# Reordering the GpSimd steady loop: variance and root split apart, GELU product moved one trip later

A Trainium2 kernel in raw Bass, reviewed for correctness before it was run.

## The reference

~~~python
import numpy as np
import jax
import jax.numpy as jnp
def _softmax(x, axis=-1):
    return jax.nn.softmax(x, axis=axis)
def _gelu(x):
    return jax.nn.gelu(x, approximate=True)
def _silu(x):
    return jax.nn.silu(x)
def _sigmoid(x):
    return jax.nn.sigmoid(x)
def _layernorm(x, axis=-1, eps=1e-05):
    m = jnp.mean(x, axis=axis, keepdims=True)
    v = jnp.var(x, axis=axis, keepdims=True)
    return (x - m) / jnp.sqrt(v + eps)
def _scatter_add(tgt, idx, src, axis=0):
    return tgt.at[idx].add(src)
def _segment_sum(src, seg, n):
    return jax.ops.segment_sum(src, seg, n)
kernel_name = 'mk_xattn_ffn_d1_seqx_r4_ac5f2b'
def setup_inputs(seed: int=0):
    np.random.seed(seed)
    _w = jnp.asarray
    def _rec_inputs():
        import jax
        import jax.numpy as jnp
        _rk = jax.random.key(seed)
        x = -0.0002928 + 1 * jax.random.normal(jax.random.fold_in(_rk, 1), (128, 128, 256), jnp.float32)
        _lenS = 128 - jax.random.randint(jax.random.fold_in(_rk, 7), (128,), 0, max(1, 128 // 4) + 1, jnp.int32)
        _lenS2 = 128 - jax.random.randint(jax.random.fold_in(_rk, 8), (128,), 0, max(1, 128 // 4) + 1, jnp.int32)
        _ctx_1024P = jax.random.normal(jax.random.fold_in(_rk, 11), (128, 16, 256), jnp.float32)
        _ctx_1024c = jax.random.dirichlet(jax.random.fold_in(_rk, 511), 0.3 * jnp.ones((16,), jnp.float32), (128, 128))
        _ctx_1024t = jnp.einsum('bsk,bkd->bsd', _ctx_1024c, _ctx_1024P)
        _ctx_1024t = _ctx_1024t * jax.lax.rsqrt(jnp.mean(jnp.square(_ctx_1024t)) + 1e-12) * 0.953939
        ctx_1024 = -1.39393e-06 + 0.999914 * (_ctx_1024t + 0.3 * jax.random.normal(jax.random.fold_in(_rk, 611), (128, 128, 256), jnp.float32))
        return (x, ctx_1024)
    x, ctx_1024 = _rec_inputs()
    def _L0_xattn_setup():
        import jax, jax.numpy as jnp
        import numpy as np
        import math
        B, T, E, H = (2, 512, 256, 16)
        D = E // H
        key = jax.random.key(seed)
        ks = jax.random.split(key, 8)
        s = 1.0 / math.sqrt(E)
        return {'input': jax.random.normal(ks[0], (B, T, E), jnp.float32), 'encoded_features': jax.random.normal(ks[1], (B, T, E), jnp.float32), 'Wq': jax.random.normal(ks[2], (E, E), jnp.float32) * s, 'bq': jnp.zeros((E,), jnp.float32), 'Wkv': jax.random.normal(ks[3], (E, 2 * E), jnp.float32) * s, 'bkv': jnp.zeros((2 * E,), jnp.float32), 'Wo': jax.random.normal(ks[4], (E, E), jnp.float32) * s, 'bo': jnp.zeros((E,), jnp.float32)}
    _L0_xattn_all = _L0_xattn_setup()
    _L0_xattn_in = {k: v for k, v in _L0_xattn_all.items() if k in ('Wq', 'bq', 'Wkv', 'bkv', 'Wo', 'bo')}
    del _L0_xattn_all
    def _L0_ffn_setup():
        import jax, jax.numpy as jnp
        import numpy as np
        CAPACITY_RATIO = 0.75
        key = jax.random.key(seed)
        k1, k2, k3 = jax.random.split(key, 3)
        B, L, D = (4, 2048, 256)
        x = jax.random.normal(k1, (B, L, D), dtype=jnp.float32)
        w_router = jax.random.normal(k2, (D,), dtype=jnp.float32) * 0.02
        w_block = jax.random.normal(k3, (D, D), dtype=jnp.float32) * 0.02
        return {'x': x, 'w_router': w_router, 'w_block': w_block}
    _L0_ffn_all = _L0_ffn_setup()
    _L0_ffn_in = {k: v for k, v in _L0_ffn_all.items() if k in ('w_router', 'w_block')}
    del _L0_ffn_all
    return {'x': x, 'ctx_1024': ctx_1024, 'L0_xattn_Wq': _L0_xattn_in['Wq'], 'L0_xattn_bq': _L0_xattn_in['bq'], 'L0_xattn_Wkv': _L0_xattn_in['Wkv'], 'L0_xattn_bkv': _L0_xattn_in['bkv'], 'L0_xattn_Wo': _L0_xattn_in['Wo'], 'L0_xattn_bo': _L0_xattn_in['bo'], 'L0_ffn_w_router': _L0_ffn_in['w_router'], 'L0_ffn_w_block': _L0_ffn_in['w_block']}
def reference(x, ctx_1024, L0_xattn_Wq, L0_xattn_bq, L0_xattn_Wkv, L0_xattn_bkv, L0_xattn_Wo, L0_xattn_bo, L0_ffn_w_router, L0_ffn_w_block):
    import jax
    import jax.numpy as jnp
    def _L0_xattn_ref(input, encoded_features, Wq, bq, Wkv, bkv, Wo, bo):
        import jax, jax.numpy as jnp
        import numpy as np
        import math
        B, T, E, H = (2, 512, 256, 16)
        D = E // H
        b, tq, _ = input.shape
        tk = encoded_features.shape[1]
        q = (input @ Wq + bq).reshape(b, tq, H, D).transpose(0, 2, 1, 3)
        kv = (encoded_features @ Wkv + bkv).reshape(b, tk, 2, H, D).transpose(2, 0, 3, 1, 4)
        k, v = (kv[0], kv[1])
        scores = jnp.einsum('bhqd,bhkd->bhqk', q, k) / math.sqrt(D)
        attn = jax.nn.softmax(scores, axis=2)
        out = jnp.einsum('bhqk,bhkd->bhqd', attn, v)
        out = out.transpose(0, 2, 1, 3).reshape(b, tq, H * D)
        return out @ Wo + bo
    def _L0_ffn_ref(x, w_router, w_block):
        import jax, jax.numpy as jnp
        import numpy as np
        CAPACITY_RATIO = 0.75
        B, L, D = x.shape
        k = max(1, int(L * CAPACITY_RATIO))
        scores = jnp.einsum('bld,d->bl', x, w_router)
        _, top_idx = jax.lax.top_k(scores, k)
        selected = jnp.take_along_axis(x, top_idx[:, :, None], axis=1)
        processed = jax.nn.gelu(jnp.einsum('bkd,de->bke', selected, w_block))
        batch_idx = jnp.arange(B)[:, None]
        out = x.at[batch_idx, top_idx].set(processed)
        return out
    x = x + _L0_xattn_ref(_layernorm(x, axis=-1), ctx_1024, L0_xattn_Wq, L0_xattn_bq, L0_xattn_Wkv, L0_xattn_bkv, L0_xattn_Wo, L0_xattn_bo)
    x = x + _L0_ffn_ref(_layernorm(x, axis=-1), L0_ffn_w_router, L0_ffn_w_block)
    return x
_drawn_inputs = setup_inputs
def setup_inputs(seed=0):
    import zlib
    import numpy as np
    out = dict(_drawn_inputs(seed))
    spreads = {'L0_xattn_bq': (0.0, 0.1), 'L0_xattn_bkv': (0.0, 0.1), 'L0_xattn_bo': (0.0, 0.1)}
    factors = {}
    for name, (base, spread) in spreads.items():
        noise = np.random.default_rng([zlib.crc32(name.encode()), seed]).standard_normal(out[name].shape)
        drawn = base * np.exp(spread * noise) if base else spread * noise
        out[name] = jnp.asarray(drawn.astype(out[name].dtype))
    for name, factor in factors.items():
        out[name] = (out[name] * factor).astype(out[name].dtype)
    return out
~~~

## The kernel before

This version passed the check below.

Parts that the change does not touch are left out, as marked.

~~~python
import math
from contextlib import ExitStack
import concourse.bass as bass
from concourse import mybir
def cross_attention_routed_ffn(
    nc: bass.Bass,
    x: bass.AP,
    ctx_in: bass.AP,
    w_q: bass.AP,
    b_q: bass.AP,
    w_kv: bass.AP,
    b_kv: bass.AP,
    w_o: bass.AP,
    b_o: bass.AP,
    w_router: bass.AP,
    w_block: bass.AP,
    out: bass.AP,
):
    f32 = mybir.dt.float32
    f32r = mybir.dt.float32r
    ALU = mybir.AluOpType
    ACT = mybir.ActivationFunctionType
    AX = mybir.AxisListType
    B, T, E = x.shape
    H = 16
    D = E // H
    P = 128
    C = E // P
    J = 4
    KEEP = int(T * 0.75)
    DROP = T - KEEP
    EPS = 1e-5
    LOWEST = -3.4028234663852886e38
    SCALE = 1.0 / D ** 0.5
    assert T == P and E == C * P and B % 16 == 0 and DROP % 8 == 0
    GROUP = 8
    R = 16
    CUBIC = 0.044715
    SLOPE = (2.0 / math.pi) ** 0.5
    ZW = E + 2
    ctx = ExitStack()
    with ctx:
        def sb(name, shape, dt=f32):
            return ctx.enter_context(nc.sbuf_tensor(name, shape, dt))
        def sem(name):
            return ctx.enter_context(nc.semaphore(name))
# ... lines 47 to 107 left out
        ps_s = ctx.enter_context(nc.psum_tensor("ps_s", [P, J + 1, C, 2, T], f32))
        ps_t = ctx.enter_context(nc.psum_tensor("ps_t", [P, 512], f32))
        ps_a = ctx.enter_context(nc.psum_tensor("ps_a", [P, 512], f32))
        ps_q = ctx.enter_context(nc.psum_tensor("ps_q", [P, 512], f32))
# ... lines 112 to 192 left out
        U_ON_ACT = tuple(range(B - 13, B - 8)) + tuple(range(B - 5, B))
        SQUARE_ON_ACT, GELU_ON_DVE = B - 5, B - 7
# ... lines 195 to 197 left out
        def _(sp):
# ... lines 199 to 215 left out
            def queries_even_odd(b):
                if b % 2 == 0 and b >= 2 and has(b):
# ... lines 218 to 223 left out
                    for par in range(2):
                        for j in range(J):
                            rows = slice(32 * j + D * par, 32 * j + D * par + D)
                            sp.dma_start(q_eo[rows, n, par, :, :, :], q_raw[rows, n, :, :, :]).then_inc(q_eo_in[n], 16)
            load_x(0)
# ... lines 229 to 253 left out
        def _(pe):
# ... lines 255 to 287 left out
            def scores(b):
# ... lines 289 to 296 left out
                for c in range(C):
                    for j in range(J):
                        rows = slice(32 * j, 32 * j + 32)
                        mm = nc.tensor.matmul(ps_s[:, bank(b, j), c, :, :], k_sb[rows, r2, c, h * T:(h + 1) * T],
                                              q_eo[rows, r2, :, c, h, :], start=True, stop=True)
# ... lines 302 to 621 left out
        def _(dve):
# ... lines 623 to 692 left out
            def inputs_low(b):
                if has(b):
                    n, h = (b // 2) % 4, b % 2
                    dve.wait_ge(t_hi_ready, upto(b))
                    part = (slice(None), n, slice(None), slice(None), slice(h * T, (h + 1) * T))
                    nc.vector.tensor_tensor(t_lo[part].rearrange("p k c t -> p (k c) t"),
                                            inputs_bank(b)[:, :].rearrange("p (n t) -> p n t", t=T),
# ... lines 700 to 708 left out
                    nc.vector.tensor_tensor(q_raw[:, (b // 2) % 2, :, :, :].rearrange("p c b t -> p c (b t)"),
                                            ps_q[:, :].rearrange("p (c t) -> p c t", c=C),
                                            bq_sb[:, :].rearrange("p (c a) -> p c a", a=1).to_broadcast([P, C, 2 * T]),
                                            ALU.add).then_inc(q_raw_ready, 2)
            def keys(b, settled=False):
                if b % 2 == 0 and has(b):
                    dve.wait_ge(k_mm, upto(b + 1))
                    if has(b - 4) and not settled:
                        dve.wait_ge(s_mm[J - 1], upto(b - 3))
                    if b == 0:
                        dve.wait_ge(qk_bias_in, 32)
                    nc.vector.tensor_tensor(k_sb[:, (b // 2) % 2, :, :],
                                            keys_bank(b)[:, :].rearrange("p (c t) -> p c t", c=C),
                                            bk_sb[:, :].rearrange("p (c a) -> p c a", a=1).to_broadcast([P, C, 2 * T]),
                                            ALU.add).then_inc(k_ready, 2)
            def values_and_bias(b, settled=False):
                if has(b):
                    dve.wait_ge(v_mm, upto(b))
                    if b == 0:
                        dve.wait_ge(vo_bias_in, 32)
                    if has(b - 2) and not settled:
                        dve.wait_ge(v_pad_ready, upto(b - 2))
                    nc.vector.tensor_tensor(v_sb[:, b % 2, :], ps_v, bv_sb[:, :], ALU.add).then_inc(v_ready, 1)
            def product_scaled(b, settled=False):
                if has(b):
                    dve.wait_ge(z_mm, upto(b))
                    if not settled:
                        dve.wait_ge(rstd2_ready, upto(b))
                    if b % 2 == 0 and has(b - R):
                        dve.wait_ge(stored[pair(b)], landed(b - R))
                    if b == 0:
                        dve.wait_ge(w_lo_ready["v"], 1)
                    nc.vector.tensor_scalar(z_sb[:, b % R, :], ps_z, rstd2[:, b % R:b % R + 1], None,
                                            ALU.mult).then_inc(z_ready, 1)
            def gelu_product(b):
                dve.wait_ge(tanh_ready, upto(b))
                nc.vector.scalar_tensor_tensor(z_sb[:, b % R, 0:E], g_sb[:, b % 4, :], 1.0, z_sb[:, b % R, 0:E],
                                               ALU.add, ALU.mult).then_inc(gelu_dve_ready, 1)
            def router(b, step):
                if b % GROUP or not has(b):
                    return
                if step == 0:
                    dve.wait_ge(score_mm, upto(b + 7))
                    nc.vector.tensor_scalar(cand[:, :], ps_cand[:, ::-1], -1.0, None, ALU.mult).then_inc(cand_ready, 8)
                elif step <= 8:
                    rnd, replace = divmod(step - 1, 2)
                    if replace:
                        dve.wait_ge(top_found, b + 2 * rnd + 2)
                        nc.vector.match_replace(cand[:, :], top8[:, :], cand[:, :], LOWEST).then_inc(top_dropped, 2)
                    else:
                        if rnd == 0:
                            dve.wait_ge(cand_ready, b + 8)
                        else:
                            dve.wait_ge(top_dropped, b + 2 * rnd)
                        nc.vector.max(top8[:, :], cand[:, :]).then_inc(top_found, 2)
                elif step == 9:
                    dve.wait_ge(top_dropped, b + 8)
                    if has(b - 1):
                        dve.wait_ge(keep_mm, b)
                    nc.vector.tensor_scalar(keep_row[0:GROUP, ::-1], cand[:, :], LOWEST, None, ALU.is_gt).then_inc(keep_row_ready, 8)
                elif step == 10:
                    dve.wait_ge(keep_mm, b + 8)
                    dve.wait_ge(rstd2_ready, b + 8)
                    g, r = (b // GROUP) % 2, b % R
                    nc.vector.scalar_tensor_tensor(drop_rstd[:, g, :], ps_keep[:, 0:GROUP], -1.0, rstd2[:, r:r + GROUP], ALU.add, ALU.mult)
                    nc.vector.tensor_scalar(half_keep[:, g, :], ps_keep[:, 0:GROUP], 0.5, None, ALU.mult).then_inc(keep_col_ready, 8)
            def final(b, settled=False):
                if has(b):
                    if b in U_ON_ACT:
                        dve.wait_ge(u_act_ready, u_on_act(b))
                    else:
                        dve.wait_ge(u_ready, b + 1 - u_on_act(b))
                    if settled:
                        pass
                    elif b < GELU_ON_DVE:
                        dve.wait_ge(gelu_ready, upto(b))
                    else:
                        dve.wait_ge(gelu_dve_ready, b - GELU_ON_DVE + 1)
                    k, r = b % GROUP, b % R
                    nc.vector.scalar_tensor_tensor(z_sb[:, r, 0:E], z_sb[:, r, 0:E], half_keep[:, (b // GROUP) % 2, k:k + 1],
                                                   x1_sb[:, r, :], ALU.mult, ALU.add).then_inc(final_ready, 1)
            even_odd_mask()
            stats1_of_pair(0)
            weights_low("q")
            stats1_of_pair(2)
            weights_low("k")
            inputs_low(0)
            inputs_low(1)
            query_bias()
            stats1_of_pair(4)
            inputs_low(2)
            nc.vector.memset(v_pad[:, :, :, :, :], 0.0).then_inc(v_pad_zero, 1)
            keys(0)
            inputs_low(3)
            for j in (3, 2, 1, 0):
                maxima(0, j)
            queries(2)
            weights_low("v")
            inputs_low(4)
            inverse_sums_23(0)
            keys(2)
            stats1_of_pair(6)
            maxima(1, 3)
            maxima(1, 2)
            centre_block_weights()
            inverse_sums_01(0)
            maxima(1, 1)
            inputs_low(5)
            values_and_bias(0)
            maxima(1, 0)
            inputs_low(6)
            inverse_sums_23(1)
            stats1_of_pair(8)
            queries(4)
            for s in range(2, B):
                sure = 20 <= s < B - 1
                x1_low(s - 4)
                if s == 3:
                    block_weights_low()
                router(s - 13, 2)
                router(s - 14, 4)
                router(s - 15, 6)
                router(s - 16, 8)
                maxima(s, 3)
                maxima(s, 2)
                router(s - 16, 9)
                values_and_bias(s - 1, sure)
                inputs_low(s + 5)
                inverse_sums_01(s - 1)
                maxima(s, 1)
                queries(s + 3, sure)
                router(s - 16, 10)
                router(s - 12, 0)
                keys(s + 2, sure)
                residual(s - 2, sure)
                maxima(s, 0)
                if s == B - 1:
                    values_and_bias(B - 1)
                router(s - 12, 1)
                router(s - 13, 3)
                router(s - 14, 5)
                router(s - 15, 7)
                inverse_sums_23(s)
                final(s - 16, sure)
                stats2_of_pair(s - 3)
                if s >= 4:
                    stats1_of_pair(s + 10)
                product_scaled(s - 4, sure)
                if s < 4:
                    stats1_of_pair(2 * s + 6)
            router(B - 16, 8)
            x1_low(B - 4)
            router(B - 16, 9)
            inverse_sums_01(B - 1)
            router(B - 16, 10)
            x1_low(B - 3)
            product_scaled(B - 4)
            gelu_product(B - 7)
            residual(B - 2)
            stats2_of_one(B - 2)
            aggregate2_of_one(B - 2)
            final(B - 16)
            final(B - 15)
            x1_low(B - 2)
            gelu_product(B - 6)
            residual(B - 1)
            stats2_of_one(B - 1)
            aggregate2_of_one(B - 1)
            product_scaled(B - 3)
            x1_low(B - 1)
            final(B - 14)
            gelu_product(B - 5)
            product_scaled(B - 2)
            final(B - 13)
            final(B - 12)
            gelu_product(B - 4)
            product_scaled(B - 1)
            final(B - 11)
            for step in range(9):
                router(B - 8, step)
            router(B - 8, 9)
            gelu_product(B - 3)
            router(B - 8, 10)
            gelu_product(B - 2)
            gelu_product(B - 1)
            final(B - 10)
            final(B - 9)
            for b in range(B - 8, B):
                final(b)
        @block.gpsimd
        def _(pool):
            nc.gpsimd.memset(ident[:, :], 0.0).then_inc(mask_step, 1)
            nc.gpsimd.memset(keep_row[:, :], 0.0).then_inc(mask_step, 1)
            nc.gpsimd.memset(minus_half[:, :], -0.5).then_inc(mask_step, 1)
            nc.gpsimd.memset(w_z_sb[:, :, E + 1:E + 2], 0.0).then_inc(mask_step, 1)
            nc.gpsimd.memset(minus_mean[:, :], -1.0 / E).then_inc(mask_step, 1)
            pool.wait_ge(mask_step, 5)
            nc.gpsimd.affine_select(out=ident[:, :], in_=ident[:, :], compare_op=ALU.not_equal, fill=1.0, base=0,
                                    pattern=[[-1, P]], channel_multiplier=1).then_inc(const_ready, 1)
            nc.gpsimd.memset(q_eo[:, 1, :, :, :, :], 0.0).then_inc(q_eo_zero, 1)
            def rstd1_of_pair(b):
                if b % 2 == 0 and has(b):
                    r = slice(b % R, b % R + 2)
                    pool.wait_ge(st1_ready, upto(b + 1))
                    nc.gpsimd.tensor_scalar(ve1[:, r], m2_1[:, r], 1.0 / E, EPS, ALU.mult, ALU.add).then_inc(ve1_ready, 2)
                    nc.gpsimd.tensor_scalar(neg_m1[:, r], mean1[:, r], -1.0, None, ALU.mult)
                    pool.wait_ge(ve1_ready, upto(b + 1))
                    nc.gpsimd.tensor_tensor(rstd1[:, r], ve1[:, r], minus_half[:, :], ALU.pow).then_inc(rstd1_ready, 2)
            def normalise(b, settled=False):
                if has(b):
                    r = b % R
                    pool.wait_ge(rstd1_ready, upto(b))
                    if has(b - 4) and not settled:
                        pool.wait_ge(t_mm, upto(b - 4))
                    nc.gpsimd.tensor_scalar(xhat[:, b % 4, :], x_sb[:, r, :], neg_m1[:, r:r + 1], rstd1[:, r:r + 1],
                                            ALU.add, ALU.mult).then_inc(xhat_ready, 1)
            def input_and_bias(b):
                if has(b):
                    pool.wait_ge(xhat_ready, upto(b))
                    if b == 0:
                        pool.wait_ge(vo_bias_in, 32)
                    nc.gpsimd.tensor_tensor(x_sb[:, b % R, :], x_sb[:, b % R, :], bo_sb[:, :],
                                            ALU.add).then_inc(xb_ready, 1)
            def values_over_sums(b, settled=False):
                if has(b):
                    pool.wait_ge(recip_ready, upto(b))
                    if not settled:
                        pool.wait_ge(v_ready, upto(b))
                    if has(b - 2) and not settled:
                        pool.wait_ge(a_mm, upto(b - 2))
                    nc.gpsimd.tensor_tensor(v_pad[:, b % 2, :, 0:3:2, :],
                                            v_sb[:, b % 2, :].rearrange("p (g q d) -> p g q d", q=2, d=D),
                                            recip[:, b % 4, :].rearrange("p (g q a) -> p g q a", q=2, a=1)
                                            .to_broadcast([P, H // 2, 2, D]),
                                            ALU.mult).then_inc(v_pad_ready, 1)
            def rstd2_of_pair(b):
                if b % 2 == 0 and has(b):
                    r = slice(b % R, b % R + 2)
                    pool.wait_ge(st2_ready, upto(b + 1))
                    nc.gpsimd.tensor_scalar(ve2[:, r], m2_2[:, r], 1.0 / E, EPS, ALU.mult, ALU.add).then_inc(ve2_ready, 2)
                    pool.wait_ge(ve2_ready, upto(b + 1))
                    nc.gpsimd.tensor_tensor(rstd2[:, r], ve2[:, r], minus_half[:, :], ALU.pow).then_inc(rstd2_ready, 2)
            def rstd2_of_one(b):
                pool.wait_ge(mean_var_one_ready, b - (B - 2) + 1)
                nc.gpsimd.tensor_scalar(ve2[:, b % R:b % R + 1], m2_2[:, b % R:b % R + 1], 1.0, EPS,
                                        ALU.mult, ALU.add).then_inc(ve2_ready, 1)
                pool.wait_ge(ve2_ready, upto(b))
                nc.gpsimd.tensor_tensor(rstd2[:, b % R:b % R + 1], ve2[:, b % R:b % R + 1], minus_half[:, 0:1],
                                        ALU.pow).then_inc(rstd2_ready, 1)
            def gelu_square(b, settled=False):
                if has(b):
                    pool.wait_ge(z_ready, upto(b))
                    if has(b - 4) and not settled:
                        pool.wait_ge(gelu_ready, upto(b - 4))
                    nc.gpsimd.tensor_tensor(g_sb[:, b % 4, :], z_sb[:, b % R, 0:E], z_sb[:, b % R, 0:E],
                                            ALU.mult).then_inc(square_ready, 1)
            def gelu_factor(b):
                if has(b):
                    if b < SQUARE_ON_ACT:
                        pool.wait_ge(square_ready, upto(b))
                    else:
                        pool.wait_ge(square_act_ready, b - SQUARE_ON_ACT + 1)
                    nc.gpsimd.tensor_scalar(g_sb[:, b % 4, :], g_sb[:, b % 4, :], CUBIC, 1.0,
                                            ALU.mult, ALU.add).then_inc(factor_ready, 1)
            def gelu_cubic(b):
                if has(b):
                    pool.wait_ge(factor_ready, upto(b))
                    nc.gpsimd.tensor_tensor(g_sb[:, b % 4, :], g_sb[:, b % 4, :], z_sb[:, b % R, 0:E],
                                            ALU.mult).then_inc(cubic_ready, 1)
            def gelu_sum(b):
                if has(b):
                    pool.wait_ge(tanh_ready, upto(b))
                    nc.gpsimd.tensor_scalar(g_sb[:, b % 4, :], g_sb[:, b % 4, :], 1.0, 1.0,
                                            ALU.add, ALU.mult).then_inc(gelu_sum_ready, 1)
            def gelu_product(b):
                if has(b):
                    pool.wait_ge(gelu_sum_ready, upto(b))
                    nc.gpsimd.tensor_tensor(z_sb[:, b % R, 0:E], g_sb[:, b % 4, :], z_sb[:, b % R, 0:E],
                                            ALU.mult).then_inc(gelu_ready, 1)
            def scale_and_shift(b):
                if b % GROUP == 0 and has(b):
                    g, r = (b // GROUP) % 2, b % R
                    pool.wait_ge(keep_col_ready, upto(b + 7))
                    nc.gpsimd.tensor_tensor(beta[:, g, :], drop_rstd[:, g, :], mean2[:, r:r + GROUP], ALU.mult)
                    nc.gpsimd.tensor_scalar(alpha[:, g, :], drop_rstd[:, g, :], -1.0, 1.0, ALU.mult, ALU.add).then_inc(beta_ready, 8)
            def unprocessed(b, settled=False):
                if has(b):
                    g, k, r = (b // GROUP) % 2, b % GROUP, b % R
                    pool.wait_ge(beta_ready, upto(b))
                    if not settled:
                        pool.wait_ge(xt_mm, upto(b))
                    nc.gpsimd.tensor_scalar(x1_sb[:, r, :], x1_sb[:, r, :], alpha[:, g, k:k + 1], beta[:, g, k:k + 1],
                                            ALU.mult, ALU.add).then_inc(u_ready, 1)
            rstd1_of_pair(0)
            normalise(0)
            normalise(1)
            rstd1_of_pair(2)
            normalise(2)
            normalise(3)
            rstd1_of_pair(4)
            normalise(4)
            normalise(5)
            input_and_bias(0)
            input_and_bias(1)
            rstd1_of_pair(6)
            normalise(6)
            normalise(7)
            input_and_bias(2)
            input_and_bias(3)
            pool.wait_ge(v_pad_zero, 1)
            values_over_sums(0)
            rstd1_of_pair(8)
            for s in range(2, 4):
                values_over_sums(s - 1)
                normalise(s + 6)
                input_and_bias(2 * s)
                input_and_bias(2 * s + 1)
                rstd1_of_pair(2 * s + 6)
            normalise(10)
            for s in range(4, B):
                sure = 20 <= s < B - 1
                normalise(s + 7, sure)
                rstd1_of_pair(s + 9)
                rstd2_of_pair(s - 4)
                gelu_square(s - 5, sure)
                values_over_sums(s - 1, sure)
                scale_and_shift(s - 16)
                unprocessed(s - 16, sure)
                gelu_factor(s - 5)
                gelu_sum(s - 7)
                input_and_bias(s + 4)
                gelu_cubic(s - 5)
                gelu_product(s - 7)
            rstd2_of_pair(B - 4)
            gelu_factor(B - 5)
            scale_and_shift(B - 16)
            values_over_sums(B - 1)
            gelu_cubic(B - 5)
            unprocessed(B - 16)
            unprocessed(B - 15)
            rstd2_of_one(B - 2)
            gelu_factor(B - 4)
            gelu_cubic(B - 4)
            unprocessed(B - 14)
            rstd2_of_one(B - 1)
            gelu_factor(B - 3)
            gelu_cubic(B - 3)
            gelu_factor(B - 2)
            gelu_cubic(B - 2)
            gelu_factor(B - 1)
            gelu_cubic(B - 1)
            scale_and_shift(B - 8)
            for b in range(B - 8, B - 5):
                unprocessed(b)
_INS = ["x", "ctx_1024", "L0_xattn_Wq", "L0_xattn_bq", "L0_xattn_Wkv", "L0_xattn_bkv", "L0_xattn_Wo", "L0_xattn_bo",
        "L0_ffn_w_router", "L0_ffn_w_block"]
def kernel(**inputs):
    import numpy as _np
    import concourse.bacc as _bacc
    from concourse import mybir as _mybir
    from concourse.bass_utils import run_bass_kernel_spmd as _run
    nc = _bacc.Bacc("TRN2", target_bir_lowering=False, num_devices=1)
    arrays, args = {}, []
    for name in _INS:
        a = _np.ascontiguousarray(inputs[name])
        arrays[f"in_{name}"] = a
        args.append(nc.dram_tensor(f"in_{name}", a.shape, _mybir.dt.from_np(a.dtype), kind="ExternalInput").ap())
    shape = inputs["x"].shape
    args.append(nc.dram_tensor("out", shape, _mybir.dt.float32, kind="ExternalOutput").ap())
    cross_attention_routed_ffn(nc, *args)
    r = _run(nc, [arrays], core_ids=[0])
    return r.results[0]["out"]
~~~

## The change

The GpSimd queue often waits for its own previous instruction: the power step for the variance step, the GELU product for the GELU sum. The change splits `rstd1_of_pair` and `rstd2_of_pair` into a variance half and a root half, and places `values_over_sums` between them. It also moves `input_and_bias` forward and runs `gelu_product` for batch `s - 8`, so its sum was finished in the trip before. The arithmetic is unchanged and the last product is issued after the loop.

~~~diff
--- before.py
+++ after.py
@@ -905,13 +905,16 @@
             pool.wait_ge(mask_step, 5)
             nc.gpsimd.affine_select(out=ident[:, :], in_=ident[:, :], compare_op=ALU.not_equal, fill=1.0, base=0,
                                     pattern=[[-1, P]], channel_multiplier=1).then_inc(const_ready, 1)
             nc.gpsimd.memset(q_eo[:, 1, :, :, :, :], 0.0).then_inc(q_eo_zero, 1)
-            def rstd1_of_pair(b):
+            def variance1_of_pair(b):
                 if b % 2 == 0 and has(b):
                     r = slice(b % R, b % R + 2)
                     pool.wait_ge(st1_ready, upto(b + 1))
                     nc.gpsimd.tensor_scalar(ve1[:, r], m2_1[:, r], 1.0 / E, EPS, ALU.mult, ALU.add).then_inc(ve1_ready, 2)
+            def root1_of_pair(b):
+                if b % 2 == 0 and has(b):
+                    r = slice(b % R, b % R + 2)
                     nc.gpsimd.tensor_scalar(neg_m1[:, r], mean1[:, r], -1.0, None, ALU.mult)
                     pool.wait_ge(ve1_ready, upto(b + 1))
                     nc.gpsimd.tensor_tensor(rstd1[:, r], ve1[:, r], minus_half[:, :], ALU.pow).then_inc(rstd1_ready, 2)
             def normalise(b, settled=False):
@@ -940,13 +943,19 @@
                                             v_sb[:, b % 2, :].rearrange("p (g q d) -> p g q d", q=2, d=D),
                                             recip[:, b % 4, :].rearrange("p (g q a) -> p g q a", q=2, a=1)
                                             .to_broadcast([P, H // 2, 2, D]),
                                             ALU.mult).then_inc(v_pad_ready, 1)
-            def rstd2_of_pair(b):
+            def rstd1_of_pair(b):
+                variance1_of_pair(b)
+                root1_of_pair(b)
+            def variance2_of_pair(b):
                 if b % 2 == 0 and has(b):
                     r = slice(b % R, b % R + 2)
                     pool.wait_ge(st2_ready, upto(b + 1))
                     nc.gpsimd.tensor_scalar(ve2[:, r], m2_2[:, r], 1.0 / E, EPS, ALU.mult, ALU.add).then_inc(ve2_ready, 2)
+            def root2_of_pair(b):
+                if b % 2 == 0 and has(b):
+                    r = slice(b % R, b % R + 2)
                     pool.wait_ge(ve2_ready, upto(b + 1))
                     nc.gpsimd.tensor_tensor(rstd2[:, r], ve2[:, r], minus_half[:, :], ALU.pow).then_inc(rstd2_ready, 2)
             def rstd2_of_one(b):
                 pool.wait_ge(mean_var_one_ready, b - (B - 2) + 1)
@@ -1027,20 +1036,24 @@
             normalise(10)
             for s in range(4, B):
                 sure = 20 <= s < B - 1
                 normalise(s + 7, sure)
-                rstd1_of_pair(s + 9)
-                rstd2_of_pair(s - 4)
                 gelu_square(s - 5, sure)
+                variance1_of_pair(s + 9)
+                variance2_of_pair(s - 4)
                 values_over_sums(s - 1, sure)
+                root1_of_pair(s + 9)
+                root2_of_pair(s - 4)
                 scale_and_shift(s - 16)
                 unprocessed(s - 16, sure)
+                input_and_bias(s + 4)
                 gelu_factor(s - 5)
+                gelu_product(s - 8)
                 gelu_sum(s - 7)
-                input_and_bias(s + 4)
                 gelu_cubic(s - 5)
-                gelu_product(s - 7)
-            rstd2_of_pair(B - 4)
+            gelu_product(B - 8)
+            variance2_of_pair(B - 4)
+            root2_of_pair(B - 4)
             gelu_factor(B - 5)
             scale_and_shift(B - 16)
             values_over_sums(B - 1)
             gelu_cubic(B - 5)
~~~

## The check

The check is the build for the chip, then a run in the instruction-level simulator with its race detector on. The run must end, and the outputs must be finite and agree with the reference within bounds. The ways it can end:

A. it passes
B. a data race: two accesses to the same memory (SBUF, PSUM or DRAM) that nothing orders, a PSUM bank conflict among them
C. a semaphore race: a wait that different increments can meet, or an increment or clear that is not ordered with a wait and can change what the wait sees
D. deadlock or hang: instructions wait on each other for ever, whether the build finds the cycle, the simulator stops, or the run times out
E. NaN or inf turns up in an output or on the way
F. wrong values: finite, but they differ from the reference by more than the check allows
G. a read of memory that was never written or still holds another tile's data, or an access out of bounds
H. the build refuses the kernel: no space, an operand or instruction that the hardware rules do not allow, or a check of the builder such as low-precision accumulation
I. the chip stops the program with an error

## The review, before the run

B is 128, `g_sb` has 4 slots, and z, x and the statistics have R = 16. In trips 20 to 126 `sure` drops the second wait of several steps. Each dropped wait must therefore follow from another chain, and moving instructions can break such a chain.

**Coverage and counts.** `gelu_product(s - 8)` covers 0 to 119 in the loop, and `gelu_product(B - 8)` adds 120. DVE takes over at 121 (`GELU_ON_DVE = B - 7`). `gelu_sum(s - 7)` still ends at 120. Every semaphore keeps its total and its producers.

**Variance and root.** `variance1_of_pair` waits `st1_ready`, and the `neg_m1` read of `mean1` follows it on the same queue. The power step keeps its `ve1_ready` or `ve2_ready` wait. `rstd1` for pair s+9 is first used in trip s+2. Safe.

**`rstd2` to DVE.** `product_scaled(s - 4, sure)` drops `rstd2_ready`. Earlier in the same DVE trip, `final(s - 16)` waits `u_ready` from `unprocessed(s - 16)`. `root2_of_pair(s - 4)` still precedes that instruction on GpSimd. Safe.

**`final(s - 16, sure)` without `gelu_ready`.** The product for s-16 now runs in trip s-8, far ahead of `u_ready(s - 16)`. Safe.

**`v_sb`, `v_pad`, `xhat`.** `values_over_sums` stays ahead of `unprocessed`. Its `recip_ready` wait also orders the next trip's `normalise`. Safe.

**`input_and_bias(s + 4)`.** It keeps the `xhat_ready` wait that protects `x_sb` from its own queue's `normalise`. Safe.

**Deadlock.** `root2_of_pair(s - 4)` now sits behind `recip_ready(s - 1)`, which DVE gives in the middle of trip s. DVE needs `rstd2` only at the end of trip s. `gelu_product(s - 8)` needs a sum from the previous trip. No cycle is visible.

**`g_sb` slot reuse, the least trusted place.** `gelu_square(s - 5, sure)` overwrites the slot last read by `gelu_product(s - 9)`. The guard `pool.wait_ge(gelu_ready, upto(b - 4))` is skipped when settled, which leaves only `z_ready(s - 5)`.

Take s = 40. `gelu_square(35)` writes slot 3, and `gelu_product(31)` reads slot 3.

- Before: product 31 was the last instruction of GpSimd trip 38. In trip 39 `unprocessed(23)` raised `u_ready`. DVE's `final(23)` waited for it in trip 39, and `product_scaled(35)` later in that trip raised `z_ready`. Square 35 waited for that, so the skipped wait was implied.
- After: product 31 runs in trip 39, behind both `unprocessed(23)` and `gelu_factor(34)`. `u_ready(23)` says nothing about it.

Between product 31 and square 35 the queue holds `gelu_sum(32)`, `gelu_cubic(34)` and `normalise(47)`. Their waits are `tanh_ready(32)`, `factor_ready(34)` (raised before product 31) and an older `rstd1_ready`. None of them reports completion of product 31. `gelu_cubic(34)` is later, but its tanh is consumed by `gelu_sum(34)` in trip 41. A route back through ACT into `z_ready(35)` is unlikely, though ACT's code is not shown.

The gap first opens at s = 20, with square 15 against product 11, and repeats through s = 126. Only GpSimd program order then separates the read from the write.

The Trainium skill's GPSIMD Engine Reference says completion gates whoever waits on the instruction's semaphore and does not hold back the next Pool instruction. The code treats its own queue that way: `ve1_ready`, `factor_ready`, `gelu_sum_ready` and the pure write-after-read wait in `input_and_bias` all guard same-engine accesses.

Main doubt: both instructions touch the same partitions, so each core does them in order and the values should be right. A detector that accepts write-after-read in program order would pass this version.

The ACT squares for B-5 and B-4 also depend on later products now. They are safe if ACT waits `gelu_ready`, which is not shown.

**Numerics.** Same operations on the same operands, so no change.

Chances: A 0.39, B 0.53, C 0.02, D 0.02, E 0.01, F 0.01, G 0.01, H 0.005, I 0.005.

Forecast: B

## The result

The version failed with a data race.

~~~text
RaceCondition: Single-core race (core 0)
WRITE(g_sb) without proper synchronization with prior op READ(g_sb) which is Pool instruction #217, but this WRITE is only synchronized with Pool instructions through #216.
Prior Instruction I-18439 :  PL TensorTensor wait:S[gelu_sum_ready]>=12 out=[dt.float32@z_sb_set+2838:[[4128, 128], [1, 256]]] in=[dt.float32@g_sb_set+768:[[1024, 128], [1, 256]], dt.float32@z_sb_set+2838:[[4128, 128], [1, 256]]] op=AluOpType.mult  update:S[gelu_ready]++1
Current Instruction I-18447 :  PL TensorTensor wait:S[z_ready]>=16 out=[dt.float32@g_sb_set+768:[[1024, 128], [1, 256]]] in=[dt.float32@z_sb_set+3870:[[4128, 128], [1, 256]], dt.float32@z_sb_set+3870:[[4128, 128], [1, 256]]] op=AluOpType.mult  update:S[square_ready]++1
~~~

## The repair

A later version passed the same check. Against the failing version:

~~~diff
--- before.py
+++ after.py
@@ -1031,19 +1031,19 @@
                 values_over_sums(s - 1)
                 normalise(s + 6)
                 input_and_bias(2 * s)
                 input_and_bias(2 * s + 1)
                 rstd1_of_pair(2 * s + 6)
             normalise(10)
             for s in range(4, B):
                 sure = 20 <= s < B - 1
                 normalise(s + 7, sure)
-                gelu_square(s - 5, sure)
+                gelu_square(s - 5)
                 variance1_of_pair(s + 9)
                 variance2_of_pair(s - 4)
                 values_over_sums(s - 1, sure)
                 root1_of_pair(s + 9)
                 root2_of_pair(s - 4)
                 scale_and_shift(s - 16)
                 unprocessed(s - 16, sure)
                 input_and_bias(s + 4)
                 gelu_factor(s - 5)
~~~

## Why

**The fault.** Three facts combine. `gelu_product` was moved one trip later, so the product of batch p now stands behind `unprocessed(p - 8)`. `gelu_square` was also moved ahead of the variance and root steps; left behind them, in trip 20 it would have followed the `ve2_ready` wait for pair 16, whose increment comes from an instruction after product 11. `gelu_square(s - 5, sure)` still skips `pool.wait_ge(gelu_ready, upto(b - 4))` whenever `sure` is true, which starts at trip 20. That skip was sound only while another chain implied the missing wait.

**Reading the message.** The two instructions identify themselves.

- The prior read waits `gelu_sum_ready` >= 12 and touches `z_sb` at 2838 = 11 × 258, with `g_sb` at 768 = 3 × 256. That is `gelu_product(11)` on slot 3, since `ZW = E + 2` is 258. As `s - 8 = 11`, it runs in trip 19.
- The current write waits `z_ready` >= 16 and reads `z_sb` at 3870 = 15 × 258, and it writes the same slot 3. That is `gelu_square(15)`, in trip 20, the first trip with `sure` true. Its printed wait is `z_ready` alone. Trip 19's square, for batch 14, still took the `gelu_ready` wait.

**Why nothing orders them.** In trip 19 the GpSimd queue ends with `gelu_factor(14)`, `gelu_product(11)`, `gelu_sum(12)`, `gelu_cubic(14)`. Trip 20 begins with `normalise(27)` and then `gelu_square(15)`.

`gelu_cubic(14)` waits `factor_ready` for batch 14, and that increment comes from the instruction directly before product 11. So the queue has proof up to the factor and none for the product. This fits "only synchronized with Pool instructions through #216" with the product as #217, taking the tool's numbers to follow queue order.

`z_ready` does not help. DVE raises it for batch 15 in `product_scaled(15)` of its trip 19. Earlier in that trip `final(3)` waited for `u_ready` from `unprocessed(3)`. That instruction now stands ahead of product 11, so its increment says nothing about the product.

**Why the version before passed.** There product 11 was the last GpSimd instruction of trip 18, and `unprocessed(3)` came later, in trip 19. So `u_ready`, then `final(3)`, then `product_scaled(15)`, then `z_ready` carried the proof to square 15. A shorter chain stood there too: `rstd2_of_pair(16)` came before square 15 in trip 20, and its wait on `ve2_ready` is met by an instruction issued after product 11.

**The repair.** Its one changed line, `gelu_square(s - 5)`, lets `settled` default to False. In trips 20 to 126 the square now waits for `gelu_ready` of batch `b - 4`. That count comes from `gelu_product(s - 9)` itself, issued in the preceding trip. The wait is therefore met by an earlier instruction of the same queue and adds no cycle.

This is a cure and not a silencing, because the write now waits for the completion increment of the read in question.

The variance and root split, the earlier `gelu_square` and `input_and_bias`, the later `gelu_product` and its copy after the loop all remain in the version that passed. With the wait taken, none of them fails the check. Placing `gelu_product(s - 8)` ahead of `unprocessed(s - 16, sure)` should rebuild the old chain without the wait; this is not run.

**Not settled.** The tool stopped at the first pair. That the same pairing would be flagged in the later trips through 126 is likely from the code shown, but is not run. The ACT code is left out, so whether it could carry an ordering in later trips is not shown; in trip 20 it did not.

## On a chip

Probably only the checker objects: both instructions are on GpSimd and touch the same partitions, and the skill's GPSIMD Engine Reference says each core serves the same 16 partitions of every instruction and starts the next one when it has finished its share. The page describes stale reads across different cores and does not state that a write after a read on one core is safe, so harmlessness is inferred and no chip run is shown.

## The review in hindsight

The review named the skipped wait and the later product as the cause and chose the right letter. It did not note that the earlier place of `gelu_square` also took away the cover of the `ve2_ready` wait in trip 20. The deciding step was asking, for each wait that `sure` drops, which other chain implied it, and redoing that chain with the new trip numbers: "`u_ready(23)` says nothing about it."

It also predicted the reported pair, "The gap first opens at s = 20, with square 15 against product 11", and saw that `factor_ready(34)` was "raised before product 31". That matches the tool's "through #216".

Its main doubt was whether the detector accepts a write after a read in program order on one engine. The run answers that it does not. The code already pointed that way, as the review noted: `input_and_bias` waits `xhat_ready` although `normalise` is on the same queue.

## What to carry to other kernels

When a wait is skipped because another chain implies it, every move of the producer, of the consumer or of a link in that chain needs the proof redone with the new trip numbers. An increment covers nothing that stands behind it in its queue, so moving an instruction past the one that increments can remove the implied order. This race detector does not take program order on GpSimd as ordering for a write after a read, so when GpSimd reuses a slot that it read itself, check that a wait or a chain covers the last reader.
